# A change to a kernel

A Trainium2 kernel in Tile. Each change is traced through the code before it is run; then its result is given, and at the end why.

## The inputs

From the reference program:

~~~python
kernel_name = 'mk_conv_preact_d2_conv_nchw512_8a238e'
~~~

The reference program's inputs, by name, type and shape:

~~~text
x: float32 [8, 512, 32, 32]
L0_conv_cv1_w: float32 [512, 512, 1, 1]
L0_conv_cv1_bn: float32 [4, 512]
L0_conv_cv2_w: float32 [512, 1024, 1, 1]
L0_conv_cv2_bn: float32 [4, 512]
L0_conv_m_cv1_w: float32 [2, 256, 256, 3, 3]
L0_conv_m_cv1_bn: float32 [2, 4, 256]
L0_conv_m_qkv_w: float32 [2, 768, 256, 1, 1]
L0_conv_m_rw: float32 [2, 1, 4, 64, 1, 32]
L0_conv_m_rh: float32 [2, 1, 4, 64, 32, 1]
L0_conv_m_cv2_w: float32 [2, 256, 256, 1, 1]
L0_conv_m_cv2_bn: float32 [2, 4, 256]
L1_conv_conv: float32 [512, 512, 1, 1]
L1_conv_S: float32 [512, 16]
L1_conv_T: float32 [512, 16]
~~~

## The kernel

This version passes the check below. Lines that stand in the diff are not repeated here, as marked.

~~~python
from contextlib import ExitStack
import concourse.bass as bass
import concourse.tile as tile
from concourse import mybir
from concourse.bass import ts
# ... lines 6 to 15 stand in the diff
IT = 2
F = 32
HW = F * F
HALF = 512
NBLK = 2
# ... lines 21 to 42 stand in the diff
        return ps_t.tile([P, HALF], F32, tag="bank", name=name)
    def whole(ps):
# ... lines 45 to 85 stand in the diff
    nc.gpsimd.memset(gmat, 1.0 / 16.0)
# ... lines 87 to 97 stand in the diff
    nc.gpsimd.tensor_tensor(bn_s, bn_b, mhalf, ALU.pow)
    nc.vector.tensor_tensor(bn_s, bn_s, bn_sb[:, 0], ALU.mult)
    nc.vector.tensor_tensor(bn_b, bn_sb[:, 2], bn_s, ALU.mult)
# ... lines 101 to 296 stand in the diff
        nc.vector.tensor_copy(gi, gi_i)
        full = [P, 2 * CT, NG]
        sc = s_sb.rearrange("p a k g -> p (a k) g")
        cols = small.tile([P, 4, 2 * CT], F32, tag="cols", bufs=1, name="cols")
        top, rsum, gain, idx = (cols[:, j] for j in range(4))
        def wide(v):
            return v.unsqueeze(2).to_broadcast(full)
        e, oh, lower = scr[:, 1], scr[:, 2], scr[:, 3]
        nc.vector.tensor_reduce(top, sc, AX.X, ALU.max)
        nc.vector.tensor_tensor(e, sc, wide(top), ALU.subtract)
        nc.scalar.activation(e, e, AF.Exp)
        nc.vector.tensor_reduce(rsum, e, AX.X, ALU.add)
        nc.vector.reciprocal(rsum, rsum)
        nc.vector.tensor_tensor(e, e, wide(rsum), ALU.mult)
        nc.vector.tensor_reduce(gain, e, AX.X, ALU.max)
        nc.vector.tensor_tensor(oh, e, wide(gain), ALU.is_equal)
        nc.vector.tensor_tensor(oh, oh, gi, ALU.mult)
# ... lines 314 to 320 stand in the diff
                nc.tensor.transpose(ps[:NG, ts(k, P)], oh[:, CT * a + k], ident)
            nc.vector.tensor_copy(oht[:, a], ps[:NG])
# ... lines 323 to 334 stand in the diff
            terms.append((tri, oh[:, CT + k]))
# ... lines 336 to 396 stand in the diff
    from concourse.bass_utils import run_bass_kernel_spmd
    a = {k: np.asarray(v) for k, v in inputs.items()}
# ... lines 399 to 416 stand in the diff
        "conv": tiled(a["L1_conv_conv"][:, :, 0, 0]),
        "s": tiled(a["L1_conv_S"]),
        "t": tiled(a["L1_conv_T"]),
    }
    nc = bacc.Bacc("TRN2", target_bir_lowering=False, num_devices=1)
    given, args = {}, []
    for name, v in arrays.items():
        v = np.ascontiguousarray(v)
        given[f"in_{name}"] = v
        args.append(nc.dram_tensor(f"in_{name}", v.shape, mybir.dt.from_np(v.dtype), kind="ExternalInput").ap())
    args.append(nc.dram_tensor("out_0", (NB, 512, HW), F32, kind="ExternalOutput").ap())
    with tile.TileContext(nc) as tc:
        conv_preact_kernel(tc, *args)
    r = run_bass_kernel_spmd(nc, [given], core_ids=[0])
    return r.results[0]["out_0"].reshape(NB, 512, F, F)
~~~

## The check

Each version is built for the chip and then run in the instruction-level simulator with its race detector on. The run must end, and the outputs must be finite and agree with the reference within bounds. A version can fail by a data race, a semaphore race, a deadlock, NaN or inf, wrong values, a read of memory that it has not written, or a refusal by the build. The simulator fills memory that was never written with NaN and refuses most reads of bytes that still belong to an earlier tile. Tile gives a tile its slot at its first write; tiles of one tag take their slots in the order in which the code first writes them, while other ready work may be reordered; a deadlock over slots is found when the kernel is built. The race detector takes semaphore waits and drains, with what follows from them, as order. Queue order serves between TensorE's matmuls and transposes, except in the row-tile case below; on another engine it does not order a compute instruction's write after an earlier compute instruction's read, whatever the distance. It also counts as data races, when nothing orders them, two engines on one PSUM bank and 32-partition quadrant, reads included; two matmuls from different row tiles of one tiling mode into one bank and quadrant; and two Pool instructions in which different Q7 cores both read or both write the same 16 partitions, the cores being counted from each operand's start partition. A wait on an engine's compute instruction covers its earlier compute instructions. Most reads of SBUF or PSUM bytes last written under another tensor's name are refused, padding included.

## Change 1, to the kernel above

~~~diff
--- before.py
+++ after.py
@@ -6,10 +6,13 @@
 from concourse.masks import make_identity
 from concourse._compat import with_exitstack
 F32 = mybir.dt.float32
+F32R = mybir.dt.float32r
+BF16 = mybir.dt.bfloat16
 AF = mybir.ActivationFunctionType
 ALU = mybir.AluOpType
 AX = mybir.AxisListType
 PSUM = bass.MemoryType.PSUM
+DRAM = bass.MemoryType.DRAM
 P = 128
 NB = 8
 CT = 4
@@ -21,22 +24,33 @@
 HD = 64
 NG = 16
 QB = 256
+NJ = HW // P
+WT = F // 4
+PT = 6
+POINTS = (1, 2, 3, 4, 0, 5)
+RP = (F + 2) * WT
 BN_CV1, BN_CV2, BN_M1, BN_M2, BN_ALL = 0, 4, 8, 12, 16
+W_CV1, W_CV2, W_BLK = 0, 2, 6
+N_M1 = 9
+N_MID, N_LD, N_W, N_Y, N_CV, N_T = 26, 4, 4, 4, 6, 3
 @with_exitstack
-def conv_preact_kernel(ctx: ExitStack, tc: tile.TileContext, x, cv1, cv2, mcv1, qkv, mcv2, bn, rw, rh, conv, s_in, t_in, out):
+def conv_preact_kernel(ctx: ExitStack, tc: tile.TileContext, x, win, taps, bn, rw, rh, conv, s_in, t_in, out):
     nc = tc.nc
     const = ctx.enter_context(tc.tile_pool(name="const", bufs=1))
-    big = ctx.enter_context(tc.tile_pool(name="big", bufs=6))
-    mid = ctx.enter_context(tc.tile_pool(name="mid", bufs=4))
-    xpool = ctx.enter_context(tc.tile_pool(name="xpool", bufs=8))
+    pool = ctx.enter_context(tc.tile_pool(name="pool", bufs=1))
     small = ctx.enter_context(tc.tile_pool(name="small", bufs=2))
+    dram = ctx.enter_context(tc.tile_pool(name="dram", bufs=1, space=DRAM))
     ps_a = ctx.enter_context(tc.tile_pool(name="ps_a", bufs=2, space=PSUM))
     ps_t = ctx.enter_context(tc.tile_pool(name="ps_t", bufs=2, space=PSUM))
     ps_o = ctx.enter_context(tc.tile_pool(name="ps_o", bufs=2, space=PSUM))
-    def big_tile(name, shape=(P, 2, HW)):
-        return big.tile(list(shape), F32, tag="big", name=name)
-    def mid_tile(name, shape=(P, HW)):
-        return mid.tile(list(shape), F32, tag="mid", name=name)
+    def mid(name, shape=(P, HW), dt=F32):
+        return pool.tile(list(shape), dt, tag="mid", bufs=N_MID, name=name)
+    def ld(name, shape=(P, HW)):
+        return pool.tile(list(shape), F32, tag="ld", bufs=N_LD, name=name)
+    def half_parts(name):
+        return pool.tile([P, 2, HALF], F32R, tag="cv", bufs=N_CV, name=name)
+    def half_tile(name):
+        return pool.tile([P, HALF], F32, tag="t", bufs=N_T, name=name)
     def acc_tile(name):
         return ps_a.tile([P, 2, HALF], F32, tag="acc", name=name)
     def bank(name):
@@ -45,41 +59,42 @@
         return ps.rearrange("p h n -> p (h n)")
     def rows(ap):
         return ap.rearrange("p (r c) -> p r c", c=F)
+    def rounded(dst, src, eng):
+        if eng == "v":
+            nc.vector.tensor_copy(dst, src)
+        elif eng == "p":
+            nc.gpsimd.tensor_scalar(dst, src, 1.0, 1.0, ALU.mult, ALU.mult)
+        else:
+            nc.scalar.copy(dst, src)
+    def rest(dst, src, h, eng):
+        (nc.vector if eng == "v" else nc.gpsimd).tensor_tensor(dst, src, h, ALU.subtract)
+    def parts(name, src, hi="v", lo="v"):
+        h, l = mid(f"{name}_h", dt=F32R), mid(f"{name}_l", dt=F32R)
+        rounded(h, src, hi)
+        rest(l, src, h, lo)
+        return h, l
+    def split(p, src, hi="v", lo="v"):
+        rounded(p[:, 0], src, hi)
+        rest(p[:, 1], src, p[:, 0], lo)
     def load_x(n):
         tiles = []
         for k in range(CT):
-            t = xpool.tile([P, HW], F32, tag="x", name=f"x_{n}_{k}")
+            t = ld(f"x_{n}_{k}")
             nc.sync.dma_start(out=t, in_=x[n, ts(k, P), :])
             tiles.append(t)
         return tiles
-    xs = load_x(0)
+    xs0 = load_x(0)
     bn_sb = const.tile([P, 4, BN_ALL], F32, name="bn_sb")
     nc.scalar.dma_start(out=bn_sb, in_=bn)
-    w_cv1 = const.tile([P, CT, 512], F32, name="w_cv1")
-    nc.scalar.dma_start(out=w_cv1, in_=cv1)
     s_sb = const.tile([P, 2, CT, NG], F32, name="s_sb")
     nc.scalar.dma_start(out=s_sb[:, 0], in_=s_in)
     nc.scalar.dma_start(out=s_sb[:, 1], in_=t_in)
-    w_m1 = [const.tile([P, IT, 9, 256], F32, name=f"w_m1_{i}") for i in range(NBLK)]
-    w_qkv = [const.tile([P, IT, 768], F32, name=f"w_qkv_{i}") for i in range(NBLK)]
-    w_m2 = [const.tile([P, IT, 256], F32, name=f"w_m2_{i}") for i in range(NBLK)]
-    w_cv2 = const.tile([P, 2 * CT, 512], F32, name="w_cv2")
     rw_sb = const.tile([P, NBLK, IT, F], F32, name="rw_sb")
     rh_sb = const.tile([P, NBLK, IT, F], F32, name="rh_sb")
-    def load_weights():
-        nc.sync.dma_start(out=w_m1[0], in_=mcv1[0])
-        nc.scalar.dma_start(out=w_qkv[0], in_=qkv[0])
-        nc.scalar.dma_start(out=rw_sb, in_=rw)
-        nc.scalar.dma_start(out=rh_sb, in_=rh)
-        nc.scalar.dma_start(out=w_m2[0], in_=mcv2[0])
-        nc.sync.dma_start(out=w_m1[1], in_=mcv1[1])
-        nc.sync.dma_start(out=w_qkv[1], in_=qkv[1])
-        nc.sync.dma_start(out=w_m2[1], in_=mcv2[1])
-        nc.sync.dma_start(out=w_cv2, in_=cv2)
+    nc.scalar.dma_start(out=rw_sb, in_=rw)
+    nc.scalar.dma_start(out=rh_sb, in_=rh)
     ident = const.tile([P, P], F32, name="ident")
     make_identity(nc, ident)
-    ones = const.tile([P, P], F32, name="ones")
-    nc.gpsimd.memset(ones, 1.0)
     mhalf = const.tile([P, BN_ALL], F32, name="mhalf")
     nc.gpsimd.memset(mhalf, -0.5)
     gmat = const.tile([P, P], F32, name="gmat")
@@ -87,11 +102,6 @@
     g3 = gmat.rearrange("p (g e) -> p g e", e=16)
     nc.gpsimd.affine_select(out=g3, in_=g3, pattern=[[-16, 8], [0, 16]], compare_op=ALU.is_ge, fill=0.0, base=0, channel_multiplier=1)
     nc.gpsimd.affine_select(out=g3, in_=g3, pattern=[[16, 8], [0, 16]], compare_op=ALU.is_ge, fill=0.0, base=15, channel_multiplier=-1)
-    ypad = [const.tile([P, IT, F + 2, F + 2], F32, name=f"ypad{i}") for i in range(NBLK)]
-    for t in ypad:
-        nc.vector.memset(t, 0.0)
-    def inside(i, k):
-        return ypad[i][:, k, 1 : F + 1, 1 : F + 1]
     bn_s = const.tile([P, BN_ALL], F32, name="bn_s")
     bn_b = const.tile([P, BN_ALL], F32, name="bn_b")
     nc.vector.tensor_scalar_add(bn_b, bn_sb[:, 3], 1e-3)
@@ -101,196 +111,372 @@
     nc.vector.tensor_tensor(bn_b, bn_sb[:, 1], bn_b, ALU.subtract)
     def bn_silu(dst, src, col):
         nc.scalar.activation(dst, src, AF.Silu, bias=bn_b[:, col : col + 1], scale=bn_s[:, col : col + 1])
+    class Chunk:
+        def __init__(self, name):
+            self.name, self.uses = name, 0
+            self.d = dram.tile([P, 2, 1024], F32, name=f"wd_{name}")
+        def put(self, src, at=0, hi="a", lo="v"):
+            n = src.shape[-1]
+            h, l = mid(f"ph_{self.name}_{at}", (P, n), F32R), mid(f"pl_{self.name}_{at}", (P, n), F32R)
+            rounded(h, src, hi)
+            rest(l, src, h, lo)
+            nc.sync.dma_start(out=self.d[:, 0, at : at + n], in_=h.bitcast(F32))
+            nc.sync.dma_start(out=self.d[:, 1, at : at + n], in_=l.bitcast(F32))
+        def get(self):
+            self.uses += 1
+            t = pool.tile([P, 2, 1024], F32R, tag="w", bufs=N_W, name=f"w_{self.name}_{self.uses}")
+            nc.sync.dma_start(out=t.bitcast(F32), in_=self.d)
+            return t
+    def unit(chunk, u, m=P):
+        return chunk[:, 0, u * P : u * P + m], chunk[:, 1, u * P : u * P + m]
+    chunks = {}
+    def plain_weights(first, count, lo="v"):
+        for i in range(first, first + count):
+            t = mid(f"win_{i}")
+            nc.sync.dma_start(out=t, in_=win[i])
+            chunks[i] = Chunk(f"c{i}")
+            chunks[i].put(t, lo=lo)
+    m1 = [[Chunk(f"m1_{i}_{j}") for j in range(N_M1)] for i in range(NBLK)]
+    def conv3_weights(i):
+        e, v = nc.gpsimd, nc.vector
+        for co in range(IT):
+            for dy in range(3):
+                name = f"{i}_{co}_{dy}"
+                w = mid(f"tap_{name}", (P, 3, 256))
+                nc.sync.dma_start(out=w, in_=taps[i, co, dy])
+                u = mid(f"u_{name}", (P, 4, 256))
+                s = mid(f"us_{name}", (P, 4, 256))
+                h, l, hl = (mid(f"m1{j}_{name}", (P, 4, 256), F32R) for j in range(3))
+                e.tensor_tensor(s[:, 0], w[:, 0], w[:, 2], ALU.add)
+                v.scalar_tensor_tensor(s[:, 1], w[:, 0], 0.25, w[:, 2], ALU.mult, ALU.add)
+                v.tensor_tensor(u[:, 0], s[:, 0], w[:, 1], ALU.add)
+                v.tensor_tensor(u[:, 1], s[:, 0], w[:, 1], ALU.subtract)
+                v.scalar_tensor_tensor(u[:, 2], w[:, 1], 0.5, s[:, 1], ALU.mult, ALU.add)
+                v.scalar_tensor_tensor(u[:, 3], w[:, 1], -0.5, s[:, 1], ALU.mult, ALU.add)
+                v.tensor_scalar(s[:, 0:2], u[:, 0:2], -1.0 / 6.0, None, ALU.mult)
+                v.tensor_scalar(s[:, 2:4], u[:, 2:4], 1.0 / 6.0, None, ALU.mult)
+                e.tensor_scalar(u[:, 0], w[:, 0], 0.25, 1.0, ALU.mult, ALU.mult)
+                nc.scalar.copy(h, s)
+                nc.scalar.copy(hl[:, 0], u[:, 0])
+                nc.scalar.copy(hl[:, 1], w[:, 2])
+                v.tensor_tensor(l, s, h, ALU.subtract)
+                e.tensor_tensor(hl[:, 2], u[:, 0], hl[:, 0], ALU.subtract)
+                e.tensor_tensor(hl[:, 3], w[:, 2], hl[:, 1], ALU.subtract)
+                for p in range(PT):
+                    c, at = divmod(((co * PT + p) * 3 + dy) * 256, 1024)
+                    for j, t in enumerate((h, l)):
+                        src = t[:, p] if p < 4 else hl[:, p - 4 + 2 * j]
+                        nc.sync.dma_start(out=m1[i][c].d[:, j, at : at + 256], in_=src.bitcast(F32))
     class GroupNorm:
         def __init__(self, name, tiles):
             self.name, self.tiles = name, tiles
             self.mv = small.tile([P, CT, 2], F32, tag="mv", name=f"mv_{name}")
-        def stats(self, k):
-            st = small.tile([P, 2, 6], F32, tag="st", name=f"st_{self.name}_{k}")
-            for h in range(2):
-                nc.vector.bn_stats(st[:, h], self.tiles[k][:, ts(h, HALF)])
-            nc.vector.bn_aggr(self.mv[:, k], st.rearrange("p h s -> p (h s)"))
-        def mean(self):
+            self.st = small.tile([P, CT, 2, 6], F32, tag="st", name=f"st_{name}")
+        def stats(self, k, h):
+            nc.vector.bn_stats(self.st[:, k, h], self.tiles[k][:, ts(h, HALF)])
+            if h == 1:
+                nc.vector.bn_aggr(self.mv[:, k], self.st[:, k].rearrange("p h s -> p (h s)"))
+        def finish(self):
             ps = bank(f"gm_{self.name}")
             nc.tensor.matmul(ps[:, :CT], gmat, self.mv[:, :, 0], start=True, stop=True)
-            self.gm = small.tile([P, CT], F32, tag="gm", name=f"gms_{self.name}")
-            nc.vector.tensor_copy(self.gm, ps[:, :CT])
-            self.d = small.tile([P, CT], F32, tag="gd", name=f"gd_{self.name}")
-            nc.vector.tensor_tensor(self.d, self.mv[:, :, 0], self.gm, ALU.subtract)
-            nc.vector.tensor_tensor(self.d, self.d, self.d, ALU.mult)
-            nc.vector.tensor_tensor(self.d, self.d, self.mv[:, :, 1], ALU.add)
-        def var(self):
+            gm = small.tile([P, CT], F32, tag="gm", name=f"gms_{self.name}")
+            nc.vector.tensor_copy(gm, ps[:, :CT])
+            d = small.tile([P, CT], F32, tag="gd", name=f"gd_{self.name}")
+            nc.vector.tensor_tensor(d, self.mv[:, :, 0], gm, ALU.subtract)
+            nc.vector.tensor_tensor(d, d, d, ALU.mult)
+            nc.vector.tensor_tensor(d, d, self.mv[:, :, 1], ALU.add)
             ps = bank(f"gv_{self.name}")
-            nc.tensor.matmul(ps[:, :CT], gmat, self.d, start=True, stop=True)
+            nc.tensor.matmul(ps[:, :CT], gmat, d, start=True, stop=True)
             v = small.tile([P, CT], F32, tag="gv", name=f"gvs_{self.name}")
             nc.vector.tensor_scalar_add(v, ps[:, :CT], 1e-5)
             self.rstd = small.tile([P, CT], F32, tag="gr", name=f"gr_{self.name}")
             nc.gpsimd.tensor_tensor(self.rstd, v, mhalf[:, :CT], ALU.pow)
             self.off = small.tile([P, CT], F32, tag="go", name=f"go_{self.name}")
-            nc.vector.scalar_tensor_tensor(self.off, self.gm, -1.0, self.rstd, ALU.mult, ALU.mult)
-        def apply(self):
-            xn = [big_tile(f"xn_{self.name}_{j}") for j in range(2)]
-            for k in range(CT):
-                nc.vector.tensor_scalar(
-                    xn[k // 2][:, k % 2], self.tiles[k], self.rstd[:, k : k + 1], self.off[:, k : k + 1], ALU.mult, ALU.add
-                )
-            return xn
-    def accumulate(ps, terms):
-        for n, (w, rhs) in enumerate(terms):
-            for h in range(2):
-                moving = rhs(h)
-                dst = ps[:, h]
-                if len(moving.shape) == 3:
-                    dst = rows(dst)
-                nc.tensor.matmul(dst, w, moving, start=(n == 0), stop=(n == len(terms) - 1))
-    def flat(t):
-        return lambda h: t[:, ts(h, HALF)]
-    def window(i, k, dy, dx):
-        return lambda h: ypad[i][:, k, 16 * h + dy : 16 * h + dy + 16, dx : dx + F]
-    def conv1(n, xn, after=()):
-        y0 = big_tile(f"y0_{n}")
-        for co in range(CT):
-            ps = acc_tile(f"cv1_{n}_{co}")
-            accumulate(ps, [(w_cv1[:, k, ts(co, P)], flat(xn[k // 2][:, k % 2])) for k in range(CT)])
-            if co < IT:
-                bn_silu(y0[:, co], whole(ps), BN_CV1 + co)
-            else:
-                bn_silu(inside(0, co - IT), rows(whole(ps)), BN_CV1 + co)
-            if co < len(after):
-                after[co]()
-        return y0
-    def qk_step(name, q, k, hp, it):
-        pss = [acc_tile(f"lg_{name}_{h}") for h in range(2)]
-        for jh in range(2):
-            for h in range(2):
-                r = slice(HD * h, HD * h + HD)
-                nc.tensor.matmul(pss[h][:, jh], q[r, hp, ts(it, P)], k[r, hp, ts(jh, HALF)], start=True, stop=True)
-        res = []
+            nc.vector.scalar_tensor_tensor(self.off, gm, -1.0, self.rstd, ALU.mult, ALU.mult)
+        def apply(self, k, h):
+            name = f"xn_{self.name}_{k}_{h}"
+            t, p = half_tile(name), half_parts(f"{name}_p")
+            nc.gpsimd.tensor_scalar(
+                t, self.tiles[k][:, ts(h, HALF)], self.rstd[:, k : k + 1], self.off[:, k : k + 1], ALU.mult, ALU.add
+            )
+            split(p, t, hi="a")
+            return p
+    def accumulate(ps, terms, halves=(0, 1)):
+        for n, ((wh, wl), (xh, xl)) in enumerate(terms):
+            for j, (w, v) in enumerate(((wh, xh), (wh, xl), (wl, xh))):
+                for h in halves:
+                    nc.tensor.matmul(
+                        ps[:, h], w, v[:, ts(h, HALF)], start=(n + j == 0), stop=(n == len(terms) - 1 and j == 2)
+                    )
+    def transformed(name, y):
+        res = [[None, None] for _ in range(IT)]
+        f = [[None, None] for _ in range(IT)]
+        for c in range(IT):
+            yr = rows(y[c])
+            d = mid(f"d_{name}_{c}", (P, F, WT, 4))
+            df = d.rearrange("p r t k -> p r (t k)")
+            nc.vector.tensor_tensor(df[:, :, 1:31], yr[:, :, 2:32], yr[:, :, 0:30], ALU.subtract)
+            nc.gpsimd.tensor_scalar(df[:, :, 0:1], yr[:, :, 1:2], 1.0, 1.0, ALU.mult, ALU.mult)
+            nc.gpsimd.tensor_scalar(df[:, :, 31:32], yr[:, :, 30:31], -1.0, 1.0, ALU.mult, ALU.mult)
+            ab = mid(f"ab_{name}_{c}", (P, F, WT, 2))
+            y4 = yr.rearrange("p r (t k) -> p r t k", k=4)
+            nc.vector.scalar_tensor_tensor(ab, y4[:, :, :, 0:2], -3.0, d[:, :, :, 1:3], ALU.mult, ALU.add)
+            b, a = ab[:, :, :, 0], ab[:, :, :, 1]
+            d0, e, cc, g = (d[:, :, :, k] for k in range(4))
+            for half in range(2):
+                v = mid(f"v_{name}_{c}_{half}", (P, 3, F, WT))
+                if half == 0:
+                    nc.vector.tensor_tensor(v[:, 0], a, b, ALU.add)
+                    nc.vector.tensor_tensor(v[:, 1], a, b, ALU.subtract)
+                    nc.vector.scalar_tensor_tensor(v[:, 2], e, 2.0, cc, ALU.mult, ALU.add)
+                else:
+                    nc.vector.scalar_tensor_tensor(v[:, 0], e, -2.0, cc, ALU.mult, ALU.add)
+                    nc.vector.scalar_tensor_tensor(v[:, 1], d0, -4.0, cc, ALU.mult, ALU.add)
+                    nc.vector.scalar_tensor_tensor(v[:, 2], e, -4.0, g, ALU.mult, ALU.add)
+                f[c][half] = v.rearrange("p j r t -> p j (r t)")
+        for half in range(2):
+            for c in range(IT):
+                h, l = (mid(f"v{s}_{name}_{c}_{half}", (P, 3, RP), F32R) for s in "hl")
+                for t in (h, l):
+                    edge = t.rearrange("p j (r t) -> p j r t", t=WT)[:, :, 0 : F + 2 : F + 1]
+                    nc.gpsimd.memset(edge.bitcast(F32), 0.0)
+                src, inner = f[c][half], slice(WT, WT + F * WT)
+                rounded(h[:, :, inner], src, "p")
+                rest(l[:, :, inner], src, h[:, :, inner], "v")
+                res[c][half] = (h, l)
+        return res
+    def conv3(name, i, v):
+        ws, z = {}, []
+        for co in range(IT):
+            acc = acc_tile(f"m1_{name}_{co}")
+            last = bank(f"m1b_{name}_{co}")
+            a4 = whole(acc).rearrange("p (j n) -> p j n", n=QB)
+            l2 = last.rearrange("p (j n) -> p j n", n=QB)
+            for j in range(PT):
+                dst = a4[:, j] if j < 4 else l2[:, j - 4]
+                for dy in range(3):
+                    for c in range(IT):
+                        u = ((co * PT + j) * 3 + dy) * IT + c
+                        if u // 8 not in ws:
+                            ws[u // 8] = m1[i][u // 8].get()
+                        wh, wl = unit(ws[u // 8], u % 8)
+                        vh, vl = v[c][j // 3]
+                        for n, (w, m) in enumerate(((wh, vh), (wh, vl), (wl, vh))):
+                            nc.tensor.matmul(
+                                dst, w, m[:, j % 3, dy * WT : dy * WT + QB],
+                                start=(dy + c + n == 0), stop=(dy == 2 and c == IT - 1 and n == 2),
+                            )
+            cp = mid(f"cp_{name}_{co}", (P, 2, QB))
+            nc.scalar.copy(cp, a4[:, 1:4:2])
+            st = mid(f"st_{name}_{co}", (P, 2, 2, QB))
+            nc.vector.tensor_tensor(st[:, 0], a4[:, 0:4:2], cp, ALU.add)
+            nc.vector.tensor_tensor(st[:, 1], a4[:, 0:4:2], cp, ALU.subtract)
+            s, u, t, w = st[:, 0, 0], st[:, 0, 1], st[:, 1, 0], st[:, 1, 1]
+            zp = mid(f"zp_{name}_{co}", (P, QB, 4))
+            tm = mid(f"tm_{name}_{co}", (P, 2, QB))
+            nc.vector.tensor_tensor(tm[:, 0], l2[:, 0], s, ALU.add)
+            nc.vector.scalar_tensor_tensor(tm[:, 1], w, 8.0, t, ALU.mult, ALU.add)
+            nc.vector.scalar_tensor_tensor(zp[:, :, 1], w, 2.0, t, ALU.mult, ALU.add)
+            nc.vector.scalar_tensor_tensor(zp[:, :, 2], u, 4.0, s, ALU.mult, ALU.add)
+            nc.vector.tensor_tensor(zp[:, :, 0], tm[:, 0], u, ALU.add)
+            nc.vector.tensor_tensor(zp[:, :, 3], l2[:, 1], tm[:, 1], ALU.add)
+            zf = mid(f"z_{name}_{co}")
+            bn_silu(zf, zp.rearrange("p n k -> p (n k)"), BN_M1 + IT * i + co)
+            z.append(parts(f"z_{name}_{co}", zf))
+        return z
+    def projections(name, i, z):
+        wq = chunks[W_BLK + 2 * i].get()
+        wv = chunks[W_BLK + 2 * i + 1].get()
+        lo, hi = slice(0, HD), slice(HD, P)
+        qk = []
+        for hp in range(IT):
+            kf = mid(f"kf_{name}_{hp}")
+            nc.gpsimd.tensor_tensor(
+                rows(kf),
+                rw_sb[:, i, hp].unsqueeze(1).to_broadcast([P, F, F]),
+                rh_sb[:, i, hp].unsqueeze(2).to_broadcast([P, F, F]),
+                ALU.add,
+            )
+            ps = acc_tile(f"q_{name}_{hp}")
+            accumulate(ps, [(unit(wq, 4 * hp + c), z[c]) for c in range(IT)])
+            q = [mid(f"q_{name}_{hp}_{h}", dt=F32R) for h in range(2)]
+            pf = whole(ps)
+            nc.scalar.mul(q[0][lo], pf[lo], HD**-0.5)
+            nc.scalar.mul(q[1][hi], pf[hi], HD**-0.5)
+            nc.vector.scalar_tensor_tensor(q[0][hi], pf[lo], HD**-0.5, q[0][lo], ALU.mult, ALU.subtract)
+            nc.vector.scalar_tensor_tensor(q[1][lo], pf[hi], HD**-0.5, q[1][hi], ALU.mult, ALU.subtract)
+            ps = acc_tile(f"k_{name}_{hp}")
+            accumulate(ps, [(unit(wq, 4 * hp + 2 + c), z[c]) for c in range(IT)])
+            nc.vector.tensor_tensor(kf, whole(ps), kf, ALU.add)
+            kh = mid(f"kh_{name}_{hp}", dt=F32R)
+            rounded(kh, kf, "v")
+            kx = [mid(f"kx_{name}_{hp}_{h}", dt=F32R) for h in range(2)]
+            rest(kx[0][lo], kf[lo], kh[lo], "v")
+            rest(kx[1][hi], kf[hi], kh[hi], "v")
+            nc.vector.tensor_copy(kx[0][hi], kh[lo])
+            nc.scalar.copy(kx[1][lo], kh[hi])
+            qk.append((q, kh, kx))
+        vt = []
+        for j4 in range(2):
+            ps = acc_tile(f"v_{name}_{j4}")
+            for j in range(4):
+                dst = ps[:, j // 2, ts(j % 2, 256)]
+                n = 0
+                for c in range(IT):
+                    wh, wl = unit(wv, 2 * c, 256)
+                    zh, zl = (t[:, ts(4 * j4 + j, P)] for t in z[c])
+                    for a, b in ((zh, wh), (zh, wl), (zl, wh)):
+                        nc.tensor.matmul(dst, a, b, start=(n == 0), stop=(n == 5))
+                        n += 1
+            t = mid(f"vt_{name}_{j4}", (P, 4, 256))
+            (nc.vector.tensor_copy if j4 == 0 else nc.scalar.copy)(t.rearrange("p j c -> p (j c)"), whole(ps))
+            vt.append(t)
+        return qk, vt, wv
+    def logits(name, qk, it):
+        q, kh, kx = qk
+        es = []
+        den = small.tile([P, 2], F32, tag="den", bufs=4, name=f"den_{name}")
         for h in range(2):
+            r = slice(HD * h, HD * h + HD)
+            ps = acc_tile(f"lg_{name}_{h}")
+            for jh in range(2):
+                nc.tensor.matmul(ps[:, jh], q[h][:, ts(it, P)], kx[h][:, ts(jh, HALF)], start=True, stop=False)
+            for jh in range(2):
+                nc.tensor.matmul(ps[:, jh], q[h][r, ts(it, P)], kh[r, ts(jh, HALF)], start=False, stop=True)
             nmax = small.tile([P, 1], F32, tag="nmax", bufs=4, name=f"nm_{name}_{h}")
-            nc.vector.tensor_reduce(nmax, whole(pss[h]), AX.X, ALU.max, negate=True)
-            e = mid_tile(f"e_{name}_{h}")
-            den = small.tile([P, 1], F32, tag="den", bufs=4, name=f"den_{name}_{h}")
-            nc.scalar.activation(e, whole(pss[h]), AF.Exp, bias=nmax, accum_out=den)
-            rden = small.tile([P, 1], F32, tag="rden", bufs=4, name=f"rden_{name}_{h}")
-            nc.vector.reciprocal(rden, den)
-            diag = small.tile([P, P], F32, tag="diag", bufs=4, name=f"diag_{name}_{h}")
-            nc.gpsimd.tensor_scalar(diag, ident, rden, 1.0, ALU.mult, ALU.mult)
-            res.append((e, diag))
-        return res
-    def attention(name, q, k, vt):
-        state = {}
-        def finish(hp, it, res):
+            nc.vector.tensor_reduce(nmax, whole(ps), AX.X, ALU.max, negate=True)
+            e = mid(f"e_{name}_{h}")
+            nc.scalar.activation(e, whole(ps), AF.Exp, bias=nmax, accum_out=den[:, h : h + 1])
+            es.append(e)
+        rden = small.tile([P, 2], F32, tag="rden", bufs=4, name=f"rden_{name}")
+        nc.vector.reciprocal(rden, den)
+        rd = small.tile([P, 2, HD], F32, tag="rd", bufs=3, name=f"rd_{name}")
+        nc.gpsimd.tensor_scalar(rd, rden.unsqueeze(2).to_broadcast([P, 2, HD]), 1.0, 1.0, ALU.mult, ALU.mult)
+        return es, rd
+    def attention(name, qks, vt):
+        state, res = {}, []
+        def finish(hp, it, es, rd):
             iq, i2 = divmod(it, QB // P)
-            unit = f"{name}_{hp}_{iq}"
+            u = f"{name}_{hp}_{iq}"
+            if it == 0:
+                res.append([mid(f"o{s}_{name}_{hp}", dt=F32R) for s in "hl"])
             if i2 == 0:
-                state["et"] = [big_tile(f"et_{unit}_{h}", (P, HW // P, QB)) for h in range(2)]
-                state["po"] = ps_o.tile([P, 2, QB], F32, tag="po", name=f"po_{unit}")
+                state["et"] = [[mid(f"et_{u}_{h}_{g}", (P, 4, QB)) for g in range(2)] for h in range(2)]
+                state["po"] = ps_o.tile([P, 2, QB], F32, tag="po", name=f"po_{u}")
             et, po = state["et"], state["po"]
             for h in range(2):
-                e, diag = res[h]
                 for g in range(2):
-                    pt = bank(f"pt_{unit}_{i2}_{h}_{g}").rearrange("p (j i) -> p j i", i=P)
+                    pt = bank(f"pt_{u}_{i2}_{h}_{g}").rearrange("p (j i) -> p j i", i=P)
                     for j in range(4):
-                        nc.tensor.transpose(pt[:, j], e[:, ts(4 * g + j, P)], ident)
-                    dst = et[h][:, 4 * g : 4 * g + 4, ts(i2, P)]
+                        nc.tensor.transpose(pt[:, j], es[h][:, ts(4 * g + j, P)], ident)
+                    dst = et[h][g][:, :, ts(i2, P)]
                     if g == 0:
                         nc.vector.tensor_copy(dst, pt)
                     else:
                         nc.scalar.copy(dst, pt)
-            for h in range(2):
-                nc.tensor.matmul(po[HD * h : HD * h + HD, 1, ts(i2, P)], ones[:, :HD], res[h][1], start=True, stop=True)
+            nc.tensor.transpose(po[:, 1, ts(i2, P)], rd.rearrange("p h d -> p (h d)"), ident)
             if i2 < QB // P - 1:
                 return
-            for j in range(HW // P):
+            for j in range(NJ):
                 for h in range(2):
                     c0 = P * hp + HD * h
                     nc.tensor.matmul(
-                        po[HD * h : HD * h + HD, 0], vt[:, j, c0 : c0 + HD], et[h][:, j], start=(j == 0), stop=(j == HW // P - 1)
+                        po[HD * h : HD * h + HD, 0], vt[j // 4][:, j % 4, c0 : c0 + HD], et[h][j // 4][:, j % 4],
+                        start=(j == 0), stop=(j == NJ - 1),
                     )
-            rb = small.tile([P, QB], F32, tag="rb", name=f"rb_{unit}")
+            rb = small.tile([P, QB], F32, tag="rb", name=f"rb_{u}")
             nc.scalar.copy(rb, po[:, 1])
-            nc.vector.tensor_tensor(q[:, hp, ts(iq, QB)], po[:, 0], rb, ALU.mult)
+            o = small.tile([P, QB], F32, tag="o", name=f"o_{u}")
+            nc.vector.tensor_tensor(o, po[:, 0], rb, ALU.mult)
+            oh, ol = (t[:, ts(iq, QB)] for t in res[hp])
+            rounded(oh, o, "p")
+            rest(ol, o, oh, "p")
         before = None
         for hp in range(IT):
-            for it in range(HW // P):
-                res = qk_step(f"{name}_{hp}_{it}", q, k, hp, it)
+            for it in range(NJ):
+                got = logits(f"{name}_{hp}_{it}", qks[hp], it)
                 if before:
                     finish(*before)
-                before = (hp, it, res)
+                before = (hp, it, *got)
         finish(*before)
-    def block(n, i, after=()):
-        name = f"{n}_{i}"
-        z = big_tile(f"z_{name}")
-        k = big_tile(f"k_{name}")
-        for hp in range(IT):
-            nc.gpsimd.tensor_tensor(
-                rows(k[:, hp]),
-                rw_sb[:, i, hp].unsqueeze(1).to_broadcast([P, F, F]),
-                rh_sb[:, i, hp].unsqueeze(2).to_broadcast([P, F, F]),
-                ALU.add,
-            )
+        return res
+    def block_end(n, wv, o, y):
+        ps = [acc_tile(f"m2_{n}_0_{co}") for co in range(IT)]
+        for h in range(2):
+            for co in range(IT):
+                accumulate(ps[co], [(unit(wv, 4 + IT * co + c), o[c]) for c in range(IT)], halves=(h,))
+        res = y_tiles(f"y2_{n}")
         for co in range(IT):
-            ps = acc_tile(f"m1_{name}_{co}")
-            accumulate(
-                ps, [(w_m1[i][:, c, t, ts(co, P)], window(i, c, t // 3, t % 3)) for c in range(IT) for t in range(9)]
-            )
-            bn_silu(z[:, co], whole(ps), BN_M1 + IT * i + co)
-            if co < len(after):
-                after[co]()
-        q = big_tile(f"q_{name}")
-        for hp in range(IT):
-            for sel in range(2):
-                ps = acc_tile(f"qk_{name}_{hp}_{sel}")
-                accumulate(ps, [(w_qkv[i][:, c, ts(IT * sel + hp, P)], flat(z[:, c])) for c in range(IT)])
-                if sel == 0:
-                    nc.scalar.mul(q[:, hp], whole(ps), HD**-0.5)
-                else:
-                    nc.vector.tensor_tensor(k[:, hp], whole(ps), k[:, hp], ALU.add)
-        vt = big_tile(f"vt_{name}", (P, HW // P, 256))
-        for j4 in range(2):
-            ps = acc_tile(f"v_{name}_{j4}")
-            for j in range(4):
-                for c in range(IT):
+            t = mid(f"m2s_{n}_0_{co}")
+            bn_silu(t, whole(ps[co]), BN_M2 + co)
+            nc.vector.tensor_tensor(res[co], y[co], t, ALU.add)
+        return res
+    def outer(name, ws, moving, count, h):
+        ps = [acc_tile(f"{name}_{h}_{j}") for j in range(2)]
+        w = None
+        for k in range(count):
+            if k % 2 == 0:
+                w = ws[k // 2].get()
+            p = moving(k, h)
+            for co in range(CT):
+                wh, wl = unit(w, 4 * (k % 2) + co)
+                for j, (a, b) in enumerate(((wh, p[:, 0]), (wh, p[:, 1]), (wl, p[:, 0]))):
                     nc.tensor.matmul(
-                        ps[:, j // 2, ts(j % 2, 256)],
-                        z[:, c, ts(4 * j4 + j, P)],
-                        w_qkv[i][:, c, 512:768],
-                        start=(c == 0),
-                        stop=(c == IT - 1),
+                        ps[co // 2][:, co % 2], a, b, start=(k + j == 0), stop=(k == count - 1 and j == 2)
                     )
-            dst = vt[:, 4 * j4 : 4 * j4 + 4].rearrange("p j c -> p (j c)")
-            if j4 == 0:
-                nc.vector.tensor_copy(dst, whole(ps))
+        return [ps[co // 2][:, co % 2] for co in range(CT)]
+    spilled = {}
+    def spill(p, n, k, h):
+        d = dram.tile([P, 2, HALF], F32, tag=f"sp{k}{h}", bufs=2, name=f"sp_{n}_{k}_{h}")
+        nc.sync.dma_start(out=d, in_=p.bitcast(F32))
+        spilled[n, k, h] = d
+    def conv1(n, gn, y1, h):
+        ps = outer(f"cv1_{n}", [chunks[W_CV1 + j] for j in range(2)], gn.apply, CT, h)
+        for co in (2, 3, 0, 1):
+            t = y1[co - 2][:, ts(h, HALF)] if co >= 2 else half_tile(f"y0_{n}_{co}_{h}")
+            bn_silu(t, ps[co], BN_CV1 + co)
+            p = half_parts(f"y_{n}_{co}_{h}")
+            split(p, t, hi="p")
+            spill(p, n, co, h)
+    def y_tiles(name):
+        return [pool.tile([P, HW], F32, tag="y", bufs=N_Y, name=f"{name}_{c}") for c in range(IT)]
+    def conv2(n, wv, o, y2, tiles, gn):
+        ws = [chunks[W_CV2 + j] for j in (3, 2, 0, 1)]
+        def moving(k, h):
+            name = f"c2_{n}_{k}_{h}"
+            p = half_parts(name)
+            if k < 2:
+                split(p, y3[k, h], hi="a")
+            elif k < 4:
+                split(p, y2[k - 2][:, ts(h, HALF)], hi="p")
             else:
-                nc.scalar.copy(dst, whole(ps))
-        attention(name, q, k, vt)
-        y = None if i < NBLK - 1 else big_tile(f"y3_{n}")
-        for co in range(IT):
-            ps = acc_tile(f"m2_{name}_{co}")
-            accumulate(ps, [(w_m2[i][:, c, ts(co, P)], flat(q[:, c])) for c in range(IT)])
-            t = mid_tile(f"m2s_{name}_{co}")
-            bn_silu(t, whole(ps), BN_M2 + IT * i + co)
-            dst = inside(i + 1, co) if y is None else rows(y[:, co])
-            nc.vector.tensor_tensor(dst, inside(i, co), rows(t), ALU.add)
-        return y
-    def conv2(n, tiles, y0, y3, gn):
-        for co in range(CT):
-            ps = acc_tile(f"cv2_{n}_{co}")
-            terms = [(w_cv2[:, c, ts(co, P)], flat(y0[:, c])) for c in range(IT)]
-            for i in range(NBLK):
-                terms += [(w_cv2[:, IT * (i + 1) + c, ts(co, P)], window(i, c, 1, 1)) for c in range(IT)]
-            terms += [(w_cv2[:, IT * 3 + c, ts(co, P)], flat(y3[:, c])) for c in range(IT)]
-            accumulate(ps, terms)
-            t = mid_tile(f"cv2s_{n}_{co}")
-            bn_silu(t, whole(ps), BN_CV2 + co)
-            nc.vector.tensor_tensor(tiles[co], tiles[co], t, ALU.add)
-            gn.stats(co)
-    w_l1 = const.tile([P, CT, 512], F32, name="w_l1")
+                nc.sync.dma_start(out=p.bitcast(F32), in_=spilled.pop((n, k - 4, h)))
+            return p
+        y3 = {}
+        ps = [acc_tile(f"m2_{n}_1_{co}") for co in range(IT)]
+        for h in range(2):
+            for co in range(IT):
+                accumulate(ps[co], [(unit(wv, 4 + IT * co + c), o[c]) for c in range(IT)], halves=(h,))
+        for h in range(2):
+            for co in range(IT):
+                t = y3[co, h] = half_tile(f"y3_{n}_{co}_{h}")
+                bn_silu(t, ps[co][:, h], BN_M2 + IT + co)
+                nc.vector.tensor_tensor(t, t, y2[co][:, ts(h, HALF)], ALU.add)
+        for h in range(2):
+            ps = outer(f"cv2_{n}", ws, moving, 2 * CT, h)
+            for co in range(CT):
+                t = half_tile(f"cv2s_{n}_{co}_{h}")
+                bn_silu(t, ps[co], BN_CV2 + co)
+                x = tiles[co][:, ts(h, HALF)]
+                nc.vector.tensor_tensor(x, x, t, ALU.add)
+                gn.stats(co, h)
+    w_l1 = [Chunk(f"l1_{j}") for j in range(2)]
     def last_weights():
-        weff = big_tile("weff", (P, CT, 512))
-        nc.sync.dma_start(out=weff, in_=conv)
-        scr = mid_tile("scr", (P, 8, 2 * CT, NG))
+        weffs = [mid(f"weff_{k}", (P, 2, HALF)) for k in range(2)]
+        weff = [weffs[k // 2][:, k % 2] for k in range(CT)]
+        for j in range(2):
+            nc.sync.dma_start(out=weffs[j], in_=conv[:, 2 * j : 2 * j + 2])
+        scr = mid("scr", (P, 8, 2 * CT, NG))
         gi = scr[:, 0]
         gi_i = scr[:, 7].bitcast(mybir.dt.int32)
         nc.gpsimd.iota(gi_i, pattern=[[0, 2 * CT], [1, NG]], base=-NG, channel_multiplier=0)
@@ -314,7 +500,7 @@
         nc.vector.tensor_reduce(idx, oh, AX.X, ALU.min)
         nc.vector.tensor_tensor(oh, gi, wide(idx), ALU.is_equal)
         nc.vector.tensor_tensor(lower, gi, wide(idx), ALU.is_gt)
-        oht = mid_tile("oht", (NG, 2, HALF))
+        oht = mid("oht", (NG, 2, HALF))
         for a in range(2):
             ps = bank(f"oht_{a}")
             for k in range(CT):
@@ -323,12 +509,14 @@
         for k in range(CT):
             ps = bank(f"mask_{k}")
             nc.tensor.matmul(ps, oht[:, 1, ts(k, P)], oht[:, 0], start=True, stop=True)
-            nc.vector.scalar_tensor_tensor(weff[:, k], weff[:, k], gain[:, CT + k : CT + k + 1], ps, ALU.mult, ALU.mult)
-        tri = small.tile([P, P], F32, tag="diag", bufs=4, name="tri")
+            nc.vector.scalar_tensor_tensor(weff[k], weff[k], gain[:, CT + k : CT + k + 1], ps, ALU.mult, ALU.mult)
+        one = mid("one", (P, 2, P))
+        ones, tri = one[:, 0], one[:, 1]
+        nc.gpsimd.memset(ones, 1.0)
         nc.gpsimd.affine_select(
             out=tri, in_=ones, pattern=[[1, P]], compare_op=ALU.is_gt, fill=0.0, base=0, channel_multiplier=-1
         )
-        rank = small.tile([P, CT], F32, tag="rank", bufs=1, name="rank")
+        rank = small.tile([P, 2, CT], F32, tag="rank", bufs=1, name="rank")
         for k in range(CT):
             ps = bank(f"rank_{k}")
             terms = [(ones, lower[:, CT + c]) for c in range(CT)] + [(ones, oh[:, CT + c]) for c in range(k)]
@@ -336,61 +524,102 @@
             for n, (w, rhs) in enumerate(terms):
                 nc.tensor.matmul(ps[:, :NG], w, rhs, start=(n == 0), stop=(n == len(terms) - 1))
             nc.vector.tensor_tensor(e[:, k], ps[:, :NG], oh[:, CT + k], ALU.mult)
-        nc.vector.tensor_reduce(rank, e[:, :CT], AX.X, ALU.add)
-        io = mid_tile("io", (P, 2, HALF))
+        nc.vector.tensor_reduce(rank[:, 0], e[:, :CT], AX.X, ALU.add)
+        rkr = mid("rk", (P, 2, HALF))
+        rk, row = rkr[:, 0].rearrange("p (k m) -> p k m", k=CT), rkr[:, 1]
+        ps = bank("rkt")
+        for k in range(CT):
+            nc.gpsimd.tensor_scalar(rk[:, k], rank[:, 0, k : k + 1].to_broadcast([P, P]), 1.0, 1.0, ALU.mult, ALU.mult)
+            nc.tensor.transpose(ps[:, ts(k, P)], rk[:, k], ident)
+        nc.vector.tensor_copy(row, ps)
+        io = mid("io", (P, 2, HALF))
         io_i = io[:, 1].bitcast(mybir.dt.int32)
         nc.gpsimd.iota(io_i, pattern=[[1, HALF]], base=0, channel_multiplier=0)
         nc.vector.tensor_copy(io[:, 0], io_i)
-        perm = big_tile("perm", (P, CT, 512))
-        for k in range(CT):
-            nc.vector.tensor_scalar(perm[:, k], io[:, 0], rank[:, k : k + 1], None, ALU.is_equal)
-        w1 = big_tile("w1", (P, CT, 512))
-        for o in range(CT):
-            ps = bank(f"w1_{o}")
+        pi = small.tile([P, CT], F32, tag="pi", bufs=1, name="pi")
+        pi_i = small.tile([P, CT], mybir.dt.int32, tag="pi_i", bufs=1, name="pi_i")
+        nc.gpsimd.iota(pi_i, pattern=[[P, CT]], base=0, channel_multiplier=1)
+        nc.vector.tensor_copy(pi, pi_i)
+        pts = [mid(f"pt_{k}", (P, 2, HALF)) for k in range(2)]
+        pt = [pts[k // 2][:, k % 2] for k in range(CT)]
+        for k in range(CT):
+            nc.vector.tensor_scalar(pt[k], row, pi[:, k : k + 1], None, ALU.is_equal)
+        for m in range(CT):
+            ps = bank(f"r2_{m}")
             for k in range(CT):
-                nc.tensor.matmul(ps, perm[:, k, ts(o, P)], weff[:, k], start=(k == 0), stop=(k == CT - 1))
-            nc.vector.tensor_copy(w1[:, o], ps)
+                nc.tensor.matmul(ps[:, :1], pt[k][:, ts(m, P)], rank[:, 0, k : k + 1], start=(k == 0), stop=(k == CT - 1))
+            nc.vector.tensor_copy(rank[:, 1, m : m + 1], ps[:, :1])
+        wp = [mid(f"wp_{k}", (P, 2, HALF), F32R) for k in range(CT)]
+        for k in range(CT):
+            split(wp[k], weff[k])
+        perms = [mid(f"perm_{k}", (P, 2, HALF), F32R) for k in range(2)]
+        perm = [perms[k // 2][:, k % 2] for k in range(CT)]
+        for k in range(CT):
+            nc.vector.tensor_scalar(perm[k], io[:, 0], rank[:, 1, k : k + 1], None, ALU.is_equal)
         for i in range(CT):
             ps = bank(f"w2_{i}")
             for k in range(CT):
-                nc.tensor.matmul(ps, w1[:, k, ts(i, P)], perm[:, k], start=(k == 0), stop=(k == CT - 1))
-            nc.vector.tensor_scalar(w_l1[:, i], ps, gain[:, i : i + 1], None, ALU.mult)
+                for j in range(2):
+                    nc.tensor.matmul(
+                        ps, wp[k][:, j, ts(i, P)], perm[k], start=(k + j == 0), stop=(k == CT - 1 and j == 1)
+                    )
+            wl = mid(f"wl_{i}", (P, HALF))
+            nc.vector.tensor_scalar(wl, ps, gain[:, i : i + 1], None, ALU.mult)
+            w_l1[i // 2].put(wl, (i % 2) * HALF)
     def last_conv(n, tiles, gn):
-        xn = gn.apply()
-        for co in range(CT):
-            ps = acc_tile(f"l1_{n}_{co}")
-            accumulate(ps, [(w_l1[:, k, ts(co, P)], flat(xn[k // 2][:, k % 2])) for k in range(CT)])
-            nc.vector.tensor_tensor(tiles[co], whole(ps), tiles[co], ALU.add)
-            nc.sync.dma_start(out=out[n, ts(co, P), :], in_=tiles[co])
-    gn0 = GroupNorm("a0", xs)
-    for k in range(CT):
-        gn0.stats(k)
-    gn0.mean()
-    gn0.var()
-    load_weights()
-    y0 = conv1(0, gn0.apply())
-    last_weights()
+        for h in range(2):
+            ps = outer(f"l1_{n}", w_l1, gn.apply, CT, h)
+            for co in range(CT):
+                x = tiles[co][:, ts(h, HALF)]
+                nc.vector.tensor_tensor(x, ps[co], x, ALU.add)
+                nc.sync.dma_start(out=out[n, ts(co, P), ts(h, HALF)], in_=x)
+    def norm_of(n, xs):
+        gn = GroupNorm(f"a{n}", xs)
+        for k in range(CT):
+            for h in range(2):
+                gn.stats(k, h)
+        gn.finish()
+        return gn
+    plain_weights(W_CV1, 2)
+    gn = norm_of(0, xs0)
+    y1 = y_tiles("y1_0")
+    for h in range(2):
+        conv1(0, gn, y1, h)
+    conv3_weights(0)
+    plain_weights(W_BLK, 2)
+    v = transformed("0_0", y1)
+    conv3_weights(1)
+    plain_weights(W_BLK + 2, 2)
+    plain_weights(W_CV2, 4)
+    pending = None
     for n in range(NB):
-        last = n == NB - 1
-        nxt = None if last else load_x(n + 1)
-        block(n, 0)
-        if last:
-            y3 = block(n, 1)
-        else:
-            gn0 = GroupNorm(f"a{n + 1}", nxt)
-            for k in range(CT):
-                gn0.stats(k)
-            y3 = block(n, 1, after=(gn0.mean, gn0.var))
-            xn = gn0.apply()
-        gn1 = GroupNorm(f"b{n}", xs)
-        conv2(n, xs, y0, y3, gn1)
-        if last:
-            gn1.mean()
-            gn1.var()
-        else:
-            y0 = conv1(n + 1, xn, after=(lambda: None, gn1.mean, gn1.var))
-        last_conv(n, xs, gn1)
-        xs = nxt
+        z = conv3(f"{n}_0", 0, v)
+        if pending:
+            last_conv(*pending)
+        qk, vt, wv = projections(f"{n}_0", 0, z)
+        if n < NB - 1:
+            gn = norm_of(n + 1, load_x(n + 1))
+        o = attention(f"{n}_0", qk, vt)
+        y2 = block_end(n, wv, o, y1)
+        v = transformed(f"{n}_1", y2)
+        if n < NB - 1:
+            y1 = y_tiles(f"y1_{n + 1}")
+            conv1(n + 1, gn, y1, 0)
+        z = conv3(f"{n}_1", 1, v)
+        if n < NB - 1:
+            conv1(n + 1, gn, y1, 1)
+        qk, vt, wv = projections(f"{n}_1", 1, z)
+        o = attention(f"{n}_1", qk, vt)
+        if n == 0:
+            last_weights()
+        xs = load_x(n)
+        gn2 = GroupNorm(f"b{n}", xs)
+        conv2(n, wv, o, y2, xs, gn2)
+        if n < NB - 1:
+            v = transformed(f"{n + 1}_0", y1)
+        gn2.finish()
+        pending = (n, xs, gn2)
+    last_conv(*pending)
 def kernel(**inputs):
     import numpy as np
     import concourse.bacc as bacc
@@ -399,18 +628,31 @@
     def tiled(w):
         w = w.reshape(*w.shape[:-2], -1, P, w.shape[-1])
         return np.swapaxes(w, -3, -2)
+    def units(w):
+        o, i = w.shape
+        return w.reshape(o // P, P, i // P, P).transpose(0, 3, 2, 1)
     def bn_cols(p):
         return p.reshape(4, -1, P).transpose(2, 0, 1)
-    m1, m2 = a["L0_conv_m_cv1_bn"], a["L0_conv_m_cv2_bn"]
-    bns = [a["L0_conv_cv1_bn"], a["L0_conv_cv2_bn"], *m1, *m2]
-    taps = a["L0_conv_m_cv1_w"].reshape(NBLK, 256, IT, P, 9).transpose(0, 3, 2, 4, 1)
+    bm1, bm2 = a["L0_conv_m_cv1_bn"], a["L0_conv_m_cv2_bn"]
+    bns = [a["L0_conv_cv1_bn"], a["L0_conv_cv2_bn"], *bm1, *bm2]
+    def by_inputs(w):
+        o, i = w.shape
+        return list(w.T.reshape(i // 256, 2, P, o).transpose(0, 2, 1, 3))
+    win = by_inputs(a["L0_conv_cv1_w"][:, :, 0, 0]) + by_inputs(a["L0_conv_cv2_w"][:, :, 0, 0])
+    for i in range(NBLK):
+        qkv = a["L0_conv_m_qkv_w"][i, :, :, 0, 0]
+        uq = units(qkv[:512])
+        win.append(np.stack([uq[0], uq[2], uq[1], uq[3]], 1))
+        wv = qkv[512:].T.reshape(IT, P, 256).transpose(1, 0, 2).reshape(P, 512)
+        um = units(a["L0_conv_m_cv2_w"][i, :, :, 0, 0]).transpose(1, 0, 2, 3).reshape(P, 512)
+        win.append(np.concatenate([wv, um], 1))
+    win = np.stack([w.reshape(P, 1024) for w in win])
+    w3 = a["L0_conv_m_cv1_w"].reshape(NBLK, IT, P, IT, P, 3, 3)
+    taps = w3.transpose(0, 1, 5, 4, 6, 3, 2).reshape(NBLK, IT, 3, P, 3, 256)
     arrays = {
         "x": a["x"].reshape(NB, 512, HW),
-        "cv1": tiled(a["L0_conv_cv1_w"][:, :, 0, 0].T),
-        "cv2": tiled(a["L0_conv_cv2_w"][:, :, 0, 0].T),
-        "mcv1": taps,
-        "qkv": tiled(a["L0_conv_m_qkv_w"][:, :, :, 0, 0].transpose(0, 2, 1)),
-        "mcv2": tiled(a["L0_conv_m_cv2_w"][:, :, :, 0, 0].transpose(0, 2, 1)),
+        "win": win,
+        "taps": taps,
         "bn": np.concatenate([bn_cols(p) for p in bns], axis=2),
         "rw": a["L0_conv_m_rw"].reshape(NBLK, IT, P, F).transpose(2, 0, 1, 3),
         "rh": a["L0_conv_m_rh"].reshape(NBLK, IT, P, F).transpose(2, 0, 1, 3),
~~~

### Trace

1. The hunks, in order.
 - Header: constants. One `pool` with tags mid 26, ld 4, w 4, y 4, cv 6, t 3, plus a DRAM pool. PSUM pools unchanged.
 - Helpers: `rounded`, `rest`, `split` make float32r high and low parts. Resident weights, `ones` and `ypad` go.
 - `Chunk`, `plain_weights`, `conv3_weights`: weights go to DRAM and return through tag w.
 - `GroupNorm`, `transformed`, `conv3`: per-half norm, and a six-point transform in place of nine taps.
 - `projections`, `logits`, `attention`, `block_end`, `outer`, `spill`, `conv1`, `conv2`: split products, with spills to `sp{k}{h}`.
 - `last_weights`: composed rank and a single permutation.
 - Main loop and host packing: new order, `win` and `taps`.

2. Does SBUF hold it?
 - Pool: 26*4096 = 106496, ld 16384, w 4*8192 = 32768, y 16384, cv 24576, t 6144. Sum 202752.
 - Const: bn_sb 256; s_sb, rw_sb, rh_sb, ident and gmat 512 each; mhalf, bn_s and bn_b 64 each. Sum 3008.
 - Small: mv 64, st 384, gm/gd/gv/gr/go 320, nmax/den/rden 384, rd 1536, rb 2048, o 2048, cols 128, rank/pi/pi_i 96. Sum 7008.
 - Total 212768. The Trainium skill's SBUF page leaves 224-16, about 208 KiB. It fits narrowly, barring an unseen builder allocation.
 - PSUM: 4+2+2 = 8 banks.

3. Is the transform right? With x0..x5 = y[4t-1..4t+4], d holds x2-x0, x3-x1, x4-x2, x5-x3. The edges give column 0 = y[1] and column 31 = -y[30].
 - `ab` gives b = x3-4x1 and a = x4-4x2. The six results a+b, a-b, 2e+cc, -2e+cc, -4d0+cc, -4e+g match points 1, -1, 2, -2, 0, infinity.
 - Weights: -(w0±w1+w2)/6, (w0/4±w1/2+w2)/6, w0/4, w2. `u[:, 0]` is overwritten only after `s[:, 0:2]` reads it.
 - Output: s+u+m0, t+2w, s+4u, t+8w+m5. All agree.

4. Unit indices. `conv3_weights` writes column ((co*6+p)*3+dy)*256, and `conv3` reads unit ((co*6+j)*3+dy)*2+c. First is 0; co=1,j=0,dy=0 is 36 (chunk 4, unit 4); last is 71 (chunk 8, unit 7). All 9216 columns are written, so `get` reads no unwritten byte. Edge rows 0 and 33 of each `h` and `l` are zeroed and 8..263 are written. dy=2 reads 16..271, all covered.

5. PSUM flags in `conv3`. Two 256-column groups share a bank, but group j ends (dy=2, c=1, n=2) before j+1 starts. Clearing bits keeps the finished data, by the Trainium skill's PSUM page. In `po`, transposes of the second half finish before the first half's groups begin. In `outer`, each co has its own bank.

6. Host packing. `win` is 2+4+2*2 = 10 entries. `conv2` takes chunks 3,2,0,1 for y3, y2 and spilled 0..3, matching the concat order. The q/k stack is q0,k0,q1,k1, and units 4hp+c and 4hp+2+c match. `wv` sits in units 0..3 and m2 in 4+2co+c.

7. Logits. q[0] holds high in 0-63 and low in 64-127; kx[0] holds kl then kh. The K=128 product gives qh*kl+ql*kh, and the K=64 product adds qh*kh. For h=1 the halves are swapped consistently. Does the K=64 product at rows 64-127 conflict with the K=128 one in one bank? The rule names different row tiles of one tiling mode; these are two modes, and the 128-row tile covers the other's rows. The two heads use separate `acc` tiles. A small doubt stays about how the detector orders them.

8. Can tag t with 3 slots lock? `conv2` first-writes y3[0,0], y3[1,0], y3[0,1], then y3[1,1], a fourth. y3[0,0] is released by `split(p, y3[k, h], hi="a")`, which needs only a cv slot and not the PSUM that y3[1,1] holds. It is ready work that may run earlier. y3[1,0]'s split then frees a slot for `cv2s`, while y3[0,1] and y3[1,1] hold two. There is no cycle.

9. Tag mid. In attention: q, kh and kx for two hp 10, vt 2, es 4, et 4, o 4, total 24 of 26. `transformed`: d, ab and two v for each c make 8, plus 8 outputs. `last_weights`: o 4 plus about 18. All within 26.

10. Tags ld, y, w, sp. load_x(n+1) dies at conv1 half 1, before load_x(n) writes; those die in the pending `last_conv`, issued before the next load. y1 dies at `block_end` and its slots go to y1_{n+1} while y2 stays. One `wv` is held, leaving three w slots. Spills of n and n+1 coexist.

11. Operand legality. Pool operands are SBUF only, t, y2, o and rden among them. Each VectorE op has at most one PSUM input. Two-SBUF inputs such as kf[hi], kh[hi] start in one quadrant; q[0][hi] takes pf[lo] from PSUM with q[0][lo]. Every DMA is F32 to F32 by bitcast, so no cast on sync. Pool operands start at partition 0, so the cores match. Whether the builder accepts float32r operands filled through a bitcast is not shown to fail.

12. `last_weights`. Before: w2[i, rank[rank[c]]] = weff[c,i]. Now `r2` forms rank of rank through `pt[k]`, where row equals 128k+partition, and `perm` compares it with j. Same result; 0/1 is exact, and weff is split in two parts.

13. Precision. Products keep hh, hl and lh, dropping only low*low; the transform's factors reach 8. The loss should be far below a usual bound.

14. Weighing. No fault was followed to a failure. The riskiest new access is the fourth y3 tile over three t slots, closed by the split of y3[0,0]; next are the narrow space margin and the mixed-mode accumulation. The forecast is a pass.

Verdict before the run: it passes the check (chance of passing: 77 in 100).

### Result

The version passed the check.

## Why change 1 passed

A near version deadlocked:

~~~text
DeadlockException: Deadlock detected!
Tile win_0_130 (needed by I-131, InstDMACopy from kernel.py::136) is waiting for a slot of tag 'ld' of pool 'pool' (bufs=4); all of that tag's slots are held by x_0_0_75, x_0_1_77, x_0_2_79, x_0_3_81.
If the tiles on a line above must be live at the same time, raise bufs= for their tag or give some of them another tag.
  line 670, in kernel: with tile.TileContext(nc) as tc:
~~~

From that version to this one:

~~~diff
--- before.py
+++ after.py
@@ -133,5 +133,5 @@
     def plain_weights(first, count, lo="v"):
         for i in range(first, first + count):
-            t = ld(f"win_{i}")
+            t = mid(f"win_{i}")
             nc.sync.dma_start(out=t, in_=win[i])
             chunks[i] = Chunk(f"c{i}")
~~~

The place that could most easily have broken is the start-up order. `xs0 = load_x(0)` fills all four `ld` slots (`N_LD` is 4) with `x_0_0` to `x_0_3`, and `plain_weights(W_CV1, 2)` is traced afterwards. Each x tile is read by `gn.apply` in both halves of `conv1(0, ...)`. The half-0 products need the weight chunks from `get()`, whose bytes come from `put`, which reads the `win` tile. The half-1 reads cannot run ahead: each writes a tile of tag `t`, and tiles of one tag are first written in code order, so they come after half 0's `half_tile(f"y0_{n}_{co}_{h}")` tiles, which `bn_silu` fills from half 0's products.

In the near version `t = ld(f"win_{i}")` asks for a fifth `ld` slot. `win_0` waits for an x tile to end, while the x tiles wait on products that need `win_0`. The message names the slot side of this: `win_0_130` waits on tag `ld`, held by the four x tiles. The passing line is `t = mid(f"win_{i}")`, with `N_MID` at 26, so the weights are staged without touching `ld`. Later uses of `ld` are then only `load_x`, four at a time. Each set ends before the next is first written: in `conv1` half 1, or in the pending `last_conv`.

The rule comes from the message and the stated slot rule: a tile needs a slot at its first write. The cycle through `conv1` is read from the code. The near version gave no program, so nothing of it reaches a chip.

The trace in hindsight. The forecast was right. Steps 8 to 10 carry it, as slot cycles were the real danger. Step 10 follows `ld` through the loop's loads correctly, but never asks where the `win` staging tiles live while `x_0_0` to `x_0_3` are held; step 9 does not count them in `mid` either. That start-up risk stayed open. The recounted space is 202752 + 3008 + 7008 = 212768 bytes, narrowly within about 208 KiB. The pass settles for build and simulator the space margin, the float32r operands through `bitcast`, and step 7's doubt on the K=128 then K=64 products in one bank; for the chip none of this was run. Step 13's bound was a guess that the run bore out.

To carry over. When a change stages weights through a rotating tag, list what already holds that tag's slots at the first weight load, and check whether those tiles' last readers need the very weights being staged.
